# A change to a kernel

A Trainium2 kernel in Tile for eight cores. Each change is traced through the code before it is run; then its result is given, and at the end why.

## The reference

~~~python
import numpy as np
import jax
import jax.numpy as jnp
def _softmax(x, axis=-1):
    return jax.nn.softmax(x, axis=axis)
def _gelu(x):
    return jax.nn.gelu(x, approximate=True)
def _silu(x):
    return jax.nn.silu(x)
def _sigmoid(x):
    return jax.nn.sigmoid(x)
def _layernorm(x, axis=-1, eps=1e-05):
    m = jnp.mean(x, axis=axis, keepdims=True)
    v = jnp.var(x, axis=axis, keepdims=True)
    return (x - m) / jnp.sqrt(v + eps)
def _scatter_add(tgt, idx, src, axis=0):
    return tgt.at[idx].add(src)
def _segment_sum(src, seg, n):
    return jax.ops.segment_sum(src, seg, n)
kernel_name = 'mk_xattn_ffn_d1_seqx_r8_828e6c'
def setup_float32(seed: int=0):
    np.random.seed(seed)
    _w = jnp.asarray
    def _rec_inputs():
        import jax
        import jax.numpy as jnp
        _rk = jax.random.key(0)
        x = 7.22e-05 + 1 * jax.random.normal(jax.random.fold_in(_rk, 1), (64, 128, 128), jnp.float32)
        _lenS = 128 - jax.random.randint(jax.random.fold_in(_rk, 7), (64,), 0, max(1, 128 // 4) + 1, jnp.int32)
        _lenS2 = 77 - jax.random.randint(jax.random.fold_in(_rk, 8), (64,), 0, max(1, 77 // 4) + 1, jnp.int32)
        _ctx_768P = jax.random.normal(jax.random.fold_in(_rk, 11), (64, 16, 96), jnp.float32)
        _ctx_768c = jax.random.dirichlet(jax.random.fold_in(_rk, 511), 0.3 * jnp.ones((16,), jnp.float32), (64, 77))
        _ctx_768t = jnp.einsum('bsk,bkd->bsd', _ctx_768c, _ctx_768P)
        _ctx_768t = _ctx_768t * jax.lax.rsqrt(jnp.mean(jnp.square(_ctx_768t)) + 1e-12) * 0.953939
        ctx_768 = 2.09791e-05 + 1.00001 * (_ctx_768t + 0.3 * jax.random.normal(jax.random.fold_in(_rk, 611), (64, 77, 96), jnp.float32))
        return (x, ctx_768)
    x, ctx_768 = _rec_inputs()
    def _L0_xattn_setup():
        import jax, jax.numpy as jnp
        import numpy as np
        NUM_HEADS = 16
        key = jax.random.key(0)
        ks = jax.random.split(key, 8)
        dim, cond_dim = (128, 96)
        B, N, condN = (4, 256, 128)
        s = lambda k, shp, fan: jax.random.normal(k, shp, dtype=jnp.float32) * fan ** (-0.5)
        return {'x': jax.random.normal(ks[0], (B, N, dim), dtype=jnp.float32), 'cond': jax.random.normal(ks[1], (B, condN, cond_dim), dtype=jnp.float32), 'q_w': s(ks[2], (dim, dim), dim), 'q_b': jnp.zeros((dim,), jnp.float32), 'kv_w': s(ks[3], (cond_dim, 2 * dim), cond_dim), 'kv_b': jnp.zeros((2 * dim,), jnp.float32), 'proj_w': s(ks[4], (dim, dim), dim), 'proj_b': jnp.zeros((dim,), jnp.float32)}
    _L0_xattn_all = _L0_xattn_setup()
    _L0_xattn_in = {k: v for k, v in _L0_xattn_all.items() if k in ('q_w', 'q_b', 'kv_w', 'kv_b', 'proj_w', 'proj_b')}
    del _L0_xattn_all
    def _L0_ffn_setup():
        import jax, jax.numpy as jnp
        import numpy as np
        E = 8
        K = 2
        D = 128
        H = 4 * D
        EPS = 1e-05
        TEMP = 1.5
        key = jax.random.key(0)
        ks = jax.random.split(key, 6)
        B, T = (2, 256)
        x = jax.random.normal(ks[0], (B, T, D), dtype=jnp.float32)
        gamma = jnp.ones((D,), dtype=jnp.float32)
        beta = jnp.zeros((D,), dtype=jnp.float32)
        router_w = jax.random.normal(ks[1], (E, D), dtype=jnp.float32) * 0.02
        W1 = jax.random.normal(ks[2], (E, D, H), dtype=jnp.float32) * 0.02
        W2 = jax.random.normal(ks[3], (E, H, D), dtype=jnp.float32) * 0.02
        return {'x': x, 'gamma': gamma, 'beta': beta, 'router_w': router_w, 'W1': W1, 'W2': W2}
    _L0_ffn_all = _L0_ffn_setup()
    _L0_ffn_in = {k: v for k, v in _L0_ffn_all.items() if k in ('gamma', 'beta', 'router_w', 'W1', 'W2')}
    del _L0_ffn_all
    return {'x': x, 'ctx_768': ctx_768, 'L0_xattn_q_w': _L0_xattn_in['q_w'], 'L0_xattn_q_b': _L0_xattn_in['q_b'], 'L0_xattn_kv_w': _L0_xattn_in['kv_w'], 'L0_xattn_kv_b': _L0_xattn_in['kv_b'], 'L0_xattn_proj_w': _L0_xattn_in['proj_w'], 'L0_xattn_proj_b': _L0_xattn_in['proj_b'], 'L0_ffn_gamma': _L0_ffn_in['gamma'], 'L0_ffn_beta': _L0_ffn_in['beta'], 'L0_ffn_router_w': _L0_ffn_in['router_w'], 'L0_ffn_W1': _L0_ffn_in['W1'], 'L0_ffn_W2': _L0_ffn_in['W2']}
def reference_float32(x, ctx_768, L0_xattn_q_w, L0_xattn_q_b, L0_xattn_kv_w, L0_xattn_kv_b, L0_xattn_proj_w, L0_xattn_proj_b, L0_ffn_gamma, L0_ffn_beta, L0_ffn_router_w, L0_ffn_W1, L0_ffn_W2):
    import jax
    import jax.numpy as jnp
    def _L0_xattn_ref(x, cond, q_w, q_b, kv_w, kv_b, proj_w, proj_b):
        import jax, jax.numpy as jnp
        import numpy as np
        NUM_HEADS = 16
        B, N, C = x.shape
        condN = cond.shape[1]
        H = NUM_HEADS
        hd = C // H
        scale = hd ** (-0.5)
        q = (x @ q_w + q_b).reshape(B, N, H, hd).transpose(0, 2, 1, 3)
        kv = (cond @ kv_w + kv_b).reshape(B, condN, 2, H, hd)
        k = kv[:, :, 0].transpose(0, 2, 1, 3)
        v = kv[:, :, 1].transpose(0, 2, 1, 3)
        attn = jnp.einsum('bhnd,bhmd->bhnm', q * scale, k)
        attn = jax.nn.softmax(attn, axis=-1)
        out = jnp.einsum('bhnm,bhmd->bhnd', attn, v)
        out = out.transpose(0, 2, 1, 3).reshape(B, N, C)
        return out @ proj_w + proj_b
    def _L0_ffn_ref(x, gamma, beta, router_w, W1, W2):
        import jax, jax.numpy as jnp
        import numpy as np
        E = 8
        K = 2
        D = 128
        H = 4 * D
        EPS = 1e-05
        TEMP = 1.5
        res = x
        mu = jnp.mean(x, axis=-1, keepdims=True)
        var = jnp.mean(jnp.square(x - mu), axis=-1, keepdims=True)
        xn = (x - mu) * jax.lax.rsqrt(var + EPS) * gamma + beta
        logits = jnp.einsum('btd,ed->bte', xn, router_w)
        probs = jax.nn.softmax(logits / TEMP, axis=-1)
        w, idx = jax.lax.top_k(probs, K)
        wdense = jnp.sum(jax.nn.one_hot(idx, E, dtype=w.dtype) * w[..., None], axis=-2)
        h = jax.nn.silu(jnp.einsum('btd,edf->betf', xn, W1))
        y = jnp.einsum('betf,efd->betd', h, W2)
        out = jnp.einsum('bte,betd->btd', wdense, y)
        return out + res
    x = x + _L0_xattn_ref(_layernorm(x, axis=-1), ctx_768, L0_xattn_q_w, L0_xattn_q_b, L0_xattn_kv_w, L0_xattn_kv_b, L0_xattn_proj_w, L0_xattn_proj_b)
    x = x + _L0_ffn_ref(_layernorm(x, axis=-1), L0_ffn_gamma, L0_ffn_beta, L0_ffn_router_w, L0_ffn_W1, L0_ffn_W2)
    return x
_drawn_inputs = setup_float32
def setup_float32(seed=0):
    import zlib
    import numpy as np
    out = dict(_drawn_inputs(seed))
    spreads = {'L0_xattn_q_b': (0.0, 0.347),
     'L0_xattn_kv_b': (0.0, 0.1),
     'L0_xattn_proj_b': (0.0, 0.1),
     'L0_ffn_gamma': (1.0, 0.6),
     'L0_ffn_beta': (0.0, 0.8)}
    factors = {'L0_ffn_router_w': 8.0, 'L0_ffn_W1': 8.0, 'L0_ffn_W2': 8.0}
    for name, (base, spread) in spreads.items():
        noise = np.random.default_rng([zlib.crc32(name.encode()), seed]).standard_normal(out[name].shape)
        drawn = base * np.exp(spread * noise) if base else spread * noise
        out[name] = jnp.asarray(drawn.astype(out[name].dtype))
    for name, factor in factors.items():
        out[name] = (out[name] * factor).astype(out[name].dtype)
    return out
def setup_inputs():
    return {k: jnp.asarray(v).astype(jnp.bfloat16) for k, v in setup_float32(0).items()}
def reference(**inputs):
    out = reference_float32(**{k: v.astype(jnp.float32) for k, v in inputs.items()})
    return jax.tree.map(lambda v: v.astype(jnp.bfloat16), out)
~~~

## The kernel

This version passes the check below.

~~~python
import numpy as np
import ml_dtypes
from concourse import mybir, bass
from concourse.libnrt import PhysicalAddress, logical_to_physical_core_id
from concourse.kernels.custom_comms.operand import get_peer_info
SH = ("core_a", "core_b", "hbm")
def input_shard_spec():
    return {"x": (SH, None, None), "ctx_768": (SH, None, None)}
def route_to_rank0(arm, rank):
    base = arm.logical - arm.logical % 8
    src, dst = (PhysicalAddress.from_phys(logical_to_physical_core_id(base + r, arm.node_id_4, trn_type="TRN2"),
                                          node_id=arm.node_id_4) for r in (rank, 0))
    return get_peer_info(src, dst)
def kernel(tc, ins, outs):
    nc = tc.nc
    bf = mybir.dt.bfloat16
    f32 = mybir.dt.float32
    AF = mybir.ActivationFunctionType
    OP = mybir.AluOpType
    AX = mybir.AxisListType
    x, ctx = ins["x"], ins["ctx_768"]
    out = outs[0]
    B, N, D, M, C, H, E, F = 8, 128, 128, 77, 96, 16, 8, 512
    scale = 8.0 ** -0.5
    mk_d = nc.inline_tensor(np.eye(128).astype(ml_dtypes.bfloat16))
    mf_d = nc.inline_tensor(np.eye(128, dtype=np.float32))
    from contextlib import ExitStack
    with ExitStack() as st:
        cp = st.enter_context(tc.sbuf_pool(name="cp", bufs=1))
        wk = st.enter_context(tc.sbuf_pool(name="wk", bufs=2))
        ps = st.enter_context(tc.psum_pool(name="ps", bufs=1))
        ET = mybir.EngineType
        st.enter_context(tc.manual_schedule(engines={ET.PE, ET.Activation, ET.DVE, ET.Pool, ET.SP}))
        def pA(name):
            return ps.tile([128, 2, 512], f32, name=name, tag="A", bufs=3)
        def pS(name, tag, dt=f32):
            return ps.tile([128, 512 if dt == f32 else 1024], dt, name=name, tag=tag, bufs=1)
        xs = cp.tile([128, B, D], bf, name="xs")
        cs = cp.tile([M, B, C], bf, name="cs")
        qw = cp.tile([D, D], bf, name="qw")
        kvw = cp.tile([C + 1, 2 * D], bf, name="kvw")
        cols = cp.tile([128, 3], bf, name="cols")
        idb = cp.tile([128, 128], bf, name="idb")[:]
        idf = cp.tile([128, 128], f32, name="idf")[:]
        qbr = cp.tile([1, D], bf, name="qbr")
        pb = cp.tile([128, D], bf, name="pb")
        pw = cp.tile([D, D], bf, name="pw")
        rw = cp.tile([E, D], bf, name="rw")
        w1 = cp.tile([D, E, F], bf, name="w1")
        w2 = cp.tile([128, E, 4, D], bf, name="w2")
        xr = x[:, :, :].rearrange("b n d -> n b d")
        cr = ctx[:, :, :].rearrange("b m c -> m b c")
        w1r = ins["L0_ffn_W1"][:, :, :].rearrange("e d f -> d e f")
        w2r = ins["L0_ffn_W2"][:, :, :].rearrange("e (c f) d -> f e c d", f=128)
        nc.sync.dma_start(out=xs[:, 0:2], in_=xr[:, 0:2])
        nc.scalar.dma_start(out=cs[:, 0:2], in_=cr[:, 0:2])
        nc.sync.dma_start(out=idb, in_=mk_d[:, :])
        nc.scalar.dma_start(out=kvw[0:C], in_=ins["L0_xattn_kv_w"][:, :])
        nc.sync.dma_start(out=qw[:], in_=ins["L0_xattn_q_w"][:, :])
        nc.gpsimd.dma_start(out=kvw[C:C + 1], in_=ins["L0_xattn_kv_b"][:].unsqueeze(0))
        nc.sync.dma_start(out=xs[:, 2:4], in_=xr[:, 2:4])
        nc.gpsimd.dma_start(out=qbr[:], in_=ins["L0_xattn_q_b"][:].unsqueeze(0))
        nc.sync.dma_start(out=cs[:, 2:8], in_=cr[:, 2:8])
        nc.sync.dma_start(out=xs[:, 4:8], in_=xr[:, 4:8])
        nc.sync.dma_start(out=idf, in_=mf_d[:, :])
        nc.sync.dma_start(out=pw[:], in_=ins["L0_xattn_proj_w"][:, :])
        nc.sync.dma_start(out=pb[:], in_=ins["L0_xattn_proj_b"][:].unsqueeze(0).to_broadcast([128, D]))
        nc.sync.dma_start(out=cols[:, 1:2], in_=ins["L0_ffn_gamma"][:].unsqueeze(1))
        nc.sync.dma_start(out=cols[:, 2:3], in_=ins["L0_ffn_beta"][:].unsqueeze(1))
        nc.sync.dma_start(out=rw[:], in_=ins["L0_ffn_router_w"][:, :])
        for e0 in range(0, E, 4):
            nc.sync.dma_start(out=w1[:, e0:e0 + 4], in_=w1r[:, e0:e0 + 4])
            for e in range(e0, e0 + 4):
                nc.sync.dma_start(out=w2[:, e], in_=w2r[:, e])
        nh = cp.tile([128, 8], f32, name="nh")
        nc.gpsimd.memset(nh[:], -0.5)
        dummy = cp.tile([128, 1], f32, name="dummy")
        nc.scalar.activation(dummy[:], nh[:, 0:1], AF.Exp)
        mx = cp.tile([128, 3, 2, 4, 2, 16], bf, name="mx")
        qwp = cp.tile([D, 2, 4, 2, 16], bf, name="qwp")
        qbp = cp.tile([1, 2, 4, 2, 16], bf, name="qbp")
        one = cp.tile([1, 1], bf, name="one")
        ctxT = cp.tile([C + 1, B * M], bf, name="ctxT")
        v9 = cp.tile([M, B, H, 9], bf, name="v9")
        qbs = cp.tile([128, 2], f32, name="qbs")
        colf = cp.tile([128, 2], f32, name="colf")
        gam, bet = colf[:, 0:1], colf[:, 1:2]
        rwT = cp.tile([D, E], bf, name="rwT")
        xb = cp.tile([128, B, D], f32, name="xb")
        st1 = cp.tile([128, B, 6], f32, name="st1")
        mv1 = cp.tile([128, B, 2], f32, name="mv1")
        r1 = cp.tile([128, B], f32, name="r1")
        xn = cp.tile([128, B, D], bf, name="xn")
        xnT = cp.tile([D, B * N], bf, name="xnT")
        qT = cp.tile([128, 2, B * N], bf, name="qT")
        kb = cp.tile([128, B, 4, M], bf, name="kb")
        kwm = cp.tile([C + 1, 4, D], bf, name="kwm")
        nc.vector.memset(kwm[:], 0.0)
        for j in range(2):
            nc.vector.memset(kwm[C:C + 1].rearrange("c (s j) (g k) -> c s j g k", j=2, k=32)[:, :, j, :, 16 * j + 8], 1.0)
        nc.vector.memset(ctxT[C:C + 1, :], 1.0)
        nc.vector.memset(qwp[:], 0.0)
        nc.vector.memset(qbp[:], 0.0)
        nc.vector.memset(one[:], 1.0)
        nc.vector.memset(v9[:, :, :, 8:9], 1.0)
        nc.vector.memset(mx[:], 0.0)
        def q_pad(dst, src, eng):
            for k in range(2):
                eng.tensor_copy(dst[:, k, :, :, 0:8], src[:].rearrange("d (g s j k) -> d s g j k", g=4, s=2, j=2)[:, k])
        def kwm_build():
            for j in range(4):
                src = kvw[:, 0:D].rearrange("c (g k) -> c g k", g=4)[:, :, 8 * j:8 * j + 8]
                dst = kwm[:, j].rearrange("c (g k) -> c g k", g=4)[:, :, 16 * (j % 2):16 * (j % 2) + 8]
                nc.scalar.copy(dst, src)
        def ln_stats(b0, b1):
            for b in range(b0, b1):
                nc.vector.bn_stats(st1[:, b], xs[:, b])
            for b in range(b0, b1):
                nc.vector.bn_aggr(mv1[:, b], st1[:, b])
            nc.vector.tensor_scalar(r1[:, b0:b1], mv1[:, b0:b1, 1], 1e-5, None, op0=OP.add)
            nc.gpsimd.tensor_tensor(r1[:, b0:b1], r1[:, b0:b1], nh[:, 0:b1 - b0], op=OP.pow)
        def ln_apply(b0, b1, eng):
            for b in range(b0, b1):
                eng.tensor_scalar(xn[:, b], xs[:, b], mv1[:, b, 0:1], r1[:, b:b + 1], op0=OP.subtract, op1=OP.mult)
        def q_t(b0, b1, tag):
            tp = pS("tp", tag, bf)
            for b in range(b0, b1):
                nc.tensor.transpose(tp[:, (b - b0) * 128:(b - b0 + 1) * 128], xn[:, b], idb)
            nc.scalar.copy(xnT[:, b0 * 128:b1 * 128], tp[:, 0:(b1 - b0) * 128])
        def q_bias(tag):
            qbt = pS("qbt", tag)
            for k in range(2):
                nc.tensor.matmul(qbt[:, k:k + 1], lhsT=qbp[:, k].rearrange("o g j k -> o (g j k)"), rhs=one[:], start=True, stop=True)
            nc.vector.tensor_scalar(qbs[:], qbt[:, 0:2], scale, None, op0=OP.mult)
        def q_mm(b0, b1, tag):
            w = (b1 - b0) * 128
            if tag == "A":
                o = [pA("qp")[:, 0, 0:w], pS("qp", "M")[:, 0:w]]
            else:
                t = pS("qp", tag)
                o = [t[:, k * w:(k + 1) * w] for k in range(2)]
            for k in range(2):
                nc.tensor.matmul(o[k], lhsT=qwp[:, k].rearrange("d g j k -> d (g j k)"), rhs=xnT[:, b0 * 128:b1 * 128], start=True, stop=True)
            for k in range(2):
                dst = qT[:, k, b0 * 128:b1 * 128]
                if tag == "A" and k == 1:
                    nc.vector.tensor_scalar(dst, o[k], scale, qbs[:, k:k + 1], op0=OP.mult, op1=OP.add)
                else:
                    nc.scalar.activation(dst, o[k], AF.Identity, bias=qbs[:, k:k + 1], scale=scale)
        def c_t(b0, b1, tag, copy):
            ctp = pS("ctp", tag, bf)
            for b in range(b0, b1):
                nc.tensor.transpose(ctp[0:C, (b - b0) * 78:(b - b0) * 78 + M], cs[:, b], idb[0:M, 0:M])
            copy(ctxT[0:C, b0 * M:b1 * M].rearrange("c (b m) -> c b m", m=M),
                 ctp[0:C, 0:78 * (b1 - b0)].rearrange("c (b m) -> c b m", m=78)[:, :, 0:M])
        def k_mm(b0, b1, copy, js=(0, 2)):
            w = (b1 - b0) * M
            for j0 in js:
                kp = pA("kp")
                for j in range(2):
                    nc.tensor.matmul(kp[:, j, 0:w], lhsT=kwm[:, j0 + j], rhs=ctxT[:, b0 * M:b1 * M], start=True, stop=True)
                copy(kb[:, b0:b1, j0:j0 + 2].rearrange("p b j m -> p j b m"), kp[:, :, 0:w].rearrange("p j (b m) -> p j b m", m=M))
        def k_mm1(b0, b1, j, tag):
            w = (b1 - b0) * M
            kp = pS("kp1", tag)
            nc.tensor.matmul(kp[:, 0:w], lhsT=kwm[:, j], rhs=ctxT[:, b0 * M:b1 * M], start=True, stop=True)
            nc.scalar.copy(kb[:, b0:b1, j], kp[:, 0:w].rearrange("p (b m) -> p b m", m=M))
        def v_mm(b0, b1, tag):
            vp = pS("vp", tag)
            for b in range(b0, b1):
                nc.tensor.matmul(vp[0:M, (b - b0) * 128:(b - b0 + 1) * 128], lhsT=ctxT[:, b * M:(b + 1) * M],
                                 rhs=kvw[:, D:2 * D], start=True, stop=True)
            nc.scalar.copy(v9[:, b0:b1, :, 0:8], vp[0:M, 0:(b1 - b0) * 128].rearrange("m (b h d) -> m b h d", h=H, d=8))
        x1 = cp.tile([128, B, D], f32, name="x1")
        st2 = cp.tile([128, B, 6], f32, name="st2")
        mv2 = cp.tile([128, B, 2], f32, name="mv2")
        va = cp.tile([128, 4, 2, 2], f32, name="va")
        ra = cp.tile([128, 4, 2, 2], f32, name="ra")
        zs = cp.tile([128, B, D], f32, name="zs")
        nm2 = cp.tile([128, 4, 2], f32, name="nm2")
        mr = cp.tile([128, 4, 2], f32, name="mr")
        res = cp.tile([128, B, D], f32, name="res")
        nbf = cp.tile([D, B * N], bf, name="nbf")
        lg = cp.tile([128, B, E], f32, name="lg")
        S_of, nm_of, P_of, O_of, on_of, ot_of, nf_of = {}, {}, {}, {}, {}, {}, {}
        def s_mm(b, u):
            S = pA("S")
            S_of[b, u] = S
            for k in range(2):
                for gg in range(2):
                    g = 2 * u + gg
                    nc.tensor.matmul(S[:, gg, k * 2 * M:(k + 1) * 2 * M], lhsT=qT[32 * g:32 * g + 32, k, b * 128:(b + 1) * 128],
                                     rhs=kb[32 * g:32 * g + 32, b, 2 * k:2 * k + 2].rearrange("p j m -> p (j m)"), start=True, stop=True)
        def s_max(b, u):
            S = S_of[b, u]
            nc.vector.tensor_reduce(mx[:, b % 3, :, 2 * u:2 * u + 2, :, 8].rearrange("p s g j -> p g s j"), S[:, :, 0:4 * M].rearrange("p g (s j m) -> p g s j m", s=2, m=M),
                                    op=OP.max, axis=AX.X, negate=True)
        def nm_t(b):
            S = S_of[b, 1]
            for k in range(2):
                nc.tensor.matmul(S[:, k, 320:448], lhsT=mx[:, b % 3, k].rearrange("p g j k -> p (g j k)"), rhs=idb,
                                 start=True, stop=True)
        def nm_add(b):
            qa = wk.tile([128, 2, 128], bf, name="qa")
            nc.vector.tensor_tensor(qa[:], S_of[b, 1][:, :, 320:448], qT[:, :, b * 128:(b + 1) * 128], op=OP.add)
            nm_of[b] = qa
        def t_mm(b, u):
            T = pA("T")
            qa = nm_of[b]
            for j in range(4):
                for gg in range(2):
                    g = 2 * u + gg
                    nc.tensor.matmul(T[0:M, gg, j * 128:(j + 1) * 128], lhsT=kb[32 * g:32 * g + 32, b, j],
                                     rhs=qa[32 * g:32 * g + 32, j // 2], start=True, stop=True)
            P = wk.tile([M, 2, 512], bf, name="P", bufs=3)
            nc.scalar.activation(P[:], T[0:M], AF.Exp)
            P_of[b, u] = P
        def pv(b, u):
            if b % 2 == 0 and u == 0:
                O_of[b // 2] = pS("O", "O")
            O, P = O_of[b // 2], P_of[b, u]
            for gg in range(2):
                for j in range(4):
                    h = (2 * u + gg) * 4 + j
                    c0 = (b % 2) * 144 + h * 9
                    nc.tensor.matmul(O[:, c0:c0 + 9], lhsT=P[:, gg, j * 128:(j + 1) * 128], rhs=v9[:, b, h],
                                     start=True, stop=True)
        def norm(p):
            Ov = O_of[p][:, 0:288].rearrange("p (h d) -> p h d", d=9)
            rec = wk.tile([128, 2 * H, 1], f32, name="rec")
            nc.vector.reciprocal(rec[:], Ov[:, :, 8:9])
            on = wk.tile([128, 2 * H, 8], bf, name="on")
            nc.vector.tensor_tensor(on[:], Ov[:, :, 0:8], rec[:].to_broadcast([128, 2 * H, 8]), op=OP.mult)
            on_of[p] = on
        def o_t(p, z_of=None):
            tl = pS("otp", "M")
            if z_of is not None:
                z_mm(z_of, tl, 256)
            on = on_of[p][:].rearrange("p h d -> p (h d)")
            for i in range(2):
                nc.tensor.matmul(tl[:, i * 128:(i + 1) * 128], lhsT=on[:, i * 128:(i + 1) * 128], rhs=idb, start=True, stop=True)
            ot = wk.tile([128, 256], bf, name="ot")
            (nc.scalar.copy if p < 3 else nc.vector.tensor_copy)(ot[:], tl[:, 0:256])
            ot_of[p] = ot
            if z_of is not None:
                z_out(z_of, tl, 256)
        def proj(p, z_of=None):
            pr = slice(2 * p, 2 * p + 2)
            pp = pS("pp", "M")
            if z_of is not None:
                z_mm(z_of, pp, 256)
            for i in range(2):
                nc.tensor.matmul(pp[:, i * 128:(i + 1) * 128], lhsT=ot_of[p][:, i * 128:(i + 1) * 128], rhs=pw[:], start=True, stop=True)
            nc.vector.tensor_tensor(x1[:, pr], pp[:, 0:256].rearrange("p (b d) -> p b d", d=D), xb[:, pr], op=OP.add)
            return pp
        def stat2(p):
            for b in (2 * p, 2 * p + 1):
                nc.vector.bn_stats(st2[:, b], x1[:, b])
            for b in (2 * p, 2 * p + 1):
                nc.vector.bn_aggr(mv2[:, b], st2[:, b])
        def rstd2(p):
            pr = slice(2 * p, 2 * p + 2)
            nc.vector.tensor_scalar(va[:, p, :, 0], mv2[:, pr, 1], 1e-5, None, op0=OP.add)
            nc.vector.tensor_scalar(va[:, p, :, 1], mv2[:, pr, 1], 1.0 + 1e-5, 1e-10, op0=OP.mult, op1=OP.add)
            nc.gpsimd.tensor_tensor(ra[:, p].rearrange("p b k -> p (b k)"), va[:, p].rearrange("p b k -> p (b k)"), nh[:, 0:4], op=OP.pow)
            if p < 1:
                nc.gpsimd.tensor_tensor(nm2[:, p], mv2[:, pr, 0], ra[:, p, :, 1], op=OP.mult)
                nc.gpsimd.tensor_scalar(nm2[:, p], nm2[:, p], -1.0, None, op0=OP.mult)
            nc.gpsimd.tensor_tensor(mr[:, p], mv2[:, pr, 0], ra[:, p, :, 0], op=OP.mult)
            nc.gpsimd.tensor_scalar(ra[:, p, :, 0], ra[:, p, :, 0], 1.0, None, op0=OP.add)
            for i in range(2):
                b = 2 * p + i
                nc.gpsimd.tensor_scalar(res[:, b], x1[:, b], ra[:, p, i, 0:1], mr[:, p, i:i + 1], op0=OP.mult, op1=OP.subtract)
        def zscale(p):
            for i in range(2):
                b = 2 * p + i
                if p < 1:
                    nc.scalar.activation(zs[:, b], x1[:, b], AF.Identity, bias=nm2[:, p, i:i + 1], scale=ra[:, p, i, 1:2])
                else:
                    nc.vector.tensor_scalar(zs[:, b], x1[:, b], mv2[:, b, 0:1], ra[:, p, i, 1:2], op0=OP.subtract, op1=OP.mult)
        def z_mm(p, tl, c0):
            for i in range(2):
                nc.tensor.transpose(tl[:, c0 + i * 128:c0 + (i + 1) * 128], zs[:, 2 * p + i], idf)
        def z_out(p, tl, c0):
            nf = wk.tile([128, 256], f32, name="nf")
            nc.vector.tensor_scalar(nf[:], tl[:, c0:c0 + 256], gam, bet, op0=OP.mult, op1=OP.add)
            hi = nbf[:, p * 256:(p + 1) * 256]
            nc.vector.tensor_copy(hi, nf[:])
            lo = wk.tile([128, 256], bf, name="lo")
            nc.gpsimd.tensor_tensor(lo[:], nf[:], hi, op=OP.subtract)
            lo_of[p] = lo
        lo_of = {}
        m8 = cp.tile([128, B, 8], f32, name="m8")
        def logit(p, c0=0, z_of=None):
            tl = pS("lp", "M")
            if z_of is not None:
                z_mm(z_of, tl, 256)
            for i in range(2):
                o = tl[:, c0 + i * E:c0 + (i + 1) * E]
                b = 2 * p + i
                nc.tensor.matmul(o, lhsT=nbf[:, b * 128:(b + 1) * 128], rhs=rwT[:], start=True, stop=False)
                nc.tensor.matmul(o, lhsT=lo_of[p][:, i * 128:(i + 1) * 128], rhs=rwT[:], start=False, stop=True)
            nc.vector.tensor_copy(lg[:, 2 * p:2 * p + 2], tl[:, c0:c0 + 2 * E].rearrange("p (b e) -> p b e", e=E))
            for b in (2 * p, 2 * p + 1):
                nc.vector.max(m8[:, b], lg[:, b])
            if z_of is not None:
                z_out(z_of, tl, 256)
        le = cp.tile([128, B, E], f32, name="le")
        lt = cp.tile([128, 4, E], f32, name="lt")
        sm = cp.tile([128, B, 1], f32, name="sm")
        sel = cp.tile([128, B, E], f32, name="sel")
        wd = cp.tile([128, B, E], f32, name="wd")
        def router_e(g):
            q = slice(4 * g, 4 * g + 4)
            nc.vector.tensor_tensor(le[:, q], lg[:, q], m8[:, q, 0:1].to_broadcast([128, 4, E]), op=OP.subtract)
            nc.scalar.activation(le[:, q], le[:, q], AF.Tanh, scale=0.5 / 1.5)
        def router_w(g):
            q = slice(4 * g, 4 * g + 4)
            nc.vector.tensor_scalar(lt[:], le[:, q], -1.0, 1.0, op0=OP.mult, op1=OP.add)
            nc.vector.reciprocal(lt[:], lt[:])
            nc.vector.scalar_tensor_tensor(le[:, q], le[:, q], 1.0, lt[:], op0=OP.add, op1=OP.mult)
            nc.vector.tensor_tensor(sel[:, q], lg[:, q], m8[:, q, 1:2].to_broadcast([128, 4, E]), op=OP.is_ge)
            nc.vector.tensor_reduce(sm[:, q], le[:, q], op=OP.add, axis=AX.X)
            nc.vector.reciprocal(sm[:, q], sm[:, q])
            nc.vector.tensor_tensor(sel[:, q], sel[:, q], sm[:, q].to_broadcast([128, 4, E]), op=OP.mult)
            nc.vector.tensor_tensor(wd[:, q], le[:, q], sel[:, q], op=OP.mult)
        every = cp.tile([128, B, 8, D], bf, name="every")
        yb = cp.tile([128, B, D], bf, name="yb")
        hs_of = {}
        groups = [(0, 4), (4, 7), (7, 8)]
        def mm1(g, e, c2s=(0, 1)):
            b0, b1 = groups[g]
            w = (b1 - b0) * 128
            if 0 in c2s:
                hs_of[g, e] = wk.tile([128, 4, 512], bf, name="hs", bufs=3)
            hs = hs_of[g, e]
            rhs = nbf[:, b0 * 128:b1 * 128]
            if w == 128:
                hp = pA("hp")
                for c in range(4):
                    nc.tensor.matmul(hp[:, 0, c * 128:(c + 1) * 128], lhsT=w1[:, e, c * 128:(c + 1) * 128], rhs=rhs, start=True, stop=True)
                nc.scalar.activation(hs[:, :, 0:128], hp[:, 0].rearrange("p (c n) -> p c n", c=4), AF.Silu)
                return
            for c2 in c2s:
                hp = pA("hp")
                for c in range(2):
                    nc.tensor.matmul(hp[:, c, 0:w], lhsT=w1[:, e, (2 * c2 + c) * 128:(2 * c2 + c + 1) * 128], rhs=rhs, start=True, stop=True)
                nc.scalar.activation(hs[:, 2 * c2:2 * c2 + 2, 0:w], hp[:, :, 0:w], AF.Silu)
        def mm2(g, e, tag=None):
            b0, b1 = groups[g]
            hs = hs_of[g, e]
            yp = pS("yp", tag or "OM"[e % 2])
            for t in range(b1 - b0):
                for c in range(4):
                    nc.tensor.matmul(yp[:, t * 128:(t + 1) * 128], lhsT=hs[:, c, t * 128:(t + 1) * 128], rhs=w2[:, e, c],
                                     start=(c == 0), stop=(c == 3))
            for t in range(b1 - b0):
                b = b0 + t
                o = res[:, b] if e < E - 1 else yb[:, b]
                nc.vector.scalar_tensor_tensor(o, yp[:, t * 128:(t + 1) * 128], wd[:, b, e:e + 1], res[:, b], op0=OP.mult, op1=OP.add)
        ov = out[:, :, :].rearrange("(r b) n d -> b n r d", r=8)
        def finish(k, b0, b1):
            dst = every[:, b0:b1]
            for arm in tc.SwitchCoreId([ET.Pool], n=256):
                rank = arm.logical % 8
                peer = route_to_rank0(arm, rank)
                for b in range(b0, b1):
                    cc.remote_dma(every[:, b, rank], yb[:, b], remote_sem=cc.sems[k], pid=peer.peer_pid,
                                  routing_id=peer.peer_routing_id, dma_engine_mask=peer.peer_dma_mask)
                if rank == 0:
                    inc = sum(route_to_rank0(arm, r).peer_dma_mask.bit_count() for r in range(8)) * (b1 - b0)
                    cc.wait_inc(cc.sems[k], inc, acquire=[dst])
            for b in range(b0, b1):
                nc.sync.dma_start(out=ov[b], in_=every[:, b])
        V, S, G = nc.vector.tensor_copy, nc.scalar.copy, nc.gpsimd
        G.memset(every[:, 0:2], 0.0)
        ln_stats(0, 2)
        kwm_build()
        c_t(0, 2, "O", V)
        q_pad(qwp, qw, nc.vector)
        q_pad(qbp, qbr, G)
        ln_apply(0, 2, nc.vector)
        q_bias("O")
        k_mm(0, 2, V)
        q_t(0, 2, "M")
        c_t(2, 8, "O", S)
        ln_stats(2, 4)
        q_mm(0, 2, "A")
        G.memset(every[:, 2:4], 0.0)
        s_mm(0, 0)
        s_mm(0, 1)
        ln_apply(2, 4, G)
        s_max(0, 0)
        s_max(0, 1)
        v_mm(0, 2, "M")
        k_mm(2, 8, S, (0,))
        k_mm1(2, 8, 2, "O")
        k_mm1(2, 8, 3, "M")
        nm_t(0)
        nm_add(0)
        s_mm(1, 0)
        s_max(1, 0)
        G.tensor_copy(colf[:], cols[:, 1:3])
        G.memset(every[:, 4:6], 0.0)
        for b in range(B + 1):
            odd = b % 2 == 1
            if b < B:
                t_mm(b, 0)
            if b + 1 < B:
                s_mm(b + 1, 1)
            if b == 0:
                q_t(2, 4, "M")
            if b > 0:
                pv(b - 1, 1)
            if b + 1 < B:
                s_max(b + 1, 1)
            if b == 0:
                q_mm(2, 4, "M")
                ln_stats(4, 6)
                ln_apply(4, 6, G)
            if b == 1:
                q_t(4, 6, "M")
                G.tensor_tensor(xb[:], xs[:], pb[:].unsqueeze(1).to_broadcast([128, B, D]), op=OP.add)
            if b == 2:
                v_mm(5, 8, "M")
            if b == 4:
                q_mm(6, 8, "M")
            if not odd and b >= 2:
                norm(b // 2 - 1)
            if odd and b >= 3:
                pp = proj((b - 3) // 2, 1 if b == 7 else None)
            if b == 5:
                zscale(0)
            if b == 7:
                z_out(1, pp, 256)
            if b < B:
                t_mm(b, 1)
            if b + 1 < B:
                nm_t(b + 1)
                nm_add(b + 1)
            if b + 2 < B:
                s_mm(b + 2, 0)
            if b < B:
                pv(b, 0)
            if b + 2 < B:
                s_max(b + 2, 0)
            if b == 0:
                v_mm(2, 5, "M")
            if b == 1:
                q_mm(4, 6, "M")
                ln_stats(6, 8)
                ln_apply(6, 8, G)
                G.memset(every[:, 6:8], 0.0)
            if 2 <= b < 8 and not odd:
                o_t(b // 2 - 1)
            if b == 3:
                q_t(6, 8, "M")
            if b == 5:
                tl = pS("ztp", "M")
                z_mm(0, tl, 0)
                nc.tensor.matmul(tl[:, 256:256 + E], lhsT=rw[:], rhs=idb[0:E, 0:E], start=True, stop=True)
                nc.vector.tensor_copy(rwT[:], tl[:, 256:256 + E])
                z_out(0, tl, 0)
            if odd and b >= 3:
                stat2((b - 3) // 2)
                rstd2((b - 3) // 2)
            if b == 6:
                zscale(1)
            if b == 7:
                logit(0)
                mm1(0, 0, (0,))
                logit(1)
                mm1(0, 0, (1,))
                router_e(0)
        cc = st.enter_context(tc.collective(replica_groups=[list(range(8))], shared_outs=[every[:]], sems=3))
        mm1(0, 1, (0,))
        zscale(2)
        router_w(0)
        o_t(3)
        mm1(0, 1, (1,))
        mm2(0, 0, "O")
        mm1(0, 2)
        mm2(0, 1, "M")
        mm1(0, 3)
        mm2(0, 2, "O")
        mm1(0, 4)
        pp = proj(3, 2)
        mm2(0, 3, "O")
        z_out(2, pp, 256)
        stat2(3)
        rstd2(3)
        mm1(0, 5)
        mm2(0, 4, "O")
        zscale(3)
        mm1(0, 6)
        mm2(0, 5, "M")
        mm1(0, 7)
        logit(2, 0, z_of=3)
        mm2(0, 6, "O")
        mm1(1, 0)
        logit(3)
        router_e(1)
        router_w(1)
        mm2(0, 7, "O")
        finish(0, 0, 4)
        for e in range(1, E):
            mm1(1, e)
            mm2(1, e - 1)
        mm1(2, 0)
        mm2(1, 7)
        finish(1, 4, 7)
        for e in range(1, E):
            mm1(2, e)
            mm2(2, e - 1)
        mm2(2, 7)
        finish(2, 7, 8)
~~~

## The check

Each version is built for the chip and then run in the instruction-level simulator with its race detector on. The run must end, and the outputs must be finite and agree with the reference within bounds. A version can fail by a data race, a semaphore race, a deadlock, NaN or inf, wrong values, a read of memory that it has not written, or a refusal by the build. The simulator fills memory that was never written with NaN and refuses most reads of bytes that still belong to an earlier tile. Tile gives a tile its slot at its first write; tiles of one tag take their slots in the order in which the code first writes them, while other ready work may be reordered; a deadlock over slots is found when the kernel is built.

## Change 1, to the kernel above

~~~diff
--- before.py
+++ after.py
@@ -256,10 +256,10 @@
         def stat2(p):
             for b in (2 * p, 2 * p + 1):
                 nc.vector.bn_stats(st2[:, b], x1[:, b])
+        def rstd2(p):
+            pr = slice(2 * p, 2 * p + 2)
             for b in (2 * p, 2 * p + 1):
                 nc.vector.bn_aggr(mv2[:, b], st2[:, b])
-        def rstd2(p):
-            pr = slice(2 * p, 2 * p + 2)
             nc.vector.tensor_scalar(va[:, p, :, 0], mv2[:, pr, 1], 1e-5, None, op0=OP.add)
             nc.vector.tensor_scalar(va[:, p, :, 1], mv2[:, pr, 1], 1.0 + 1e-5, 1e-10, op0=OP.mult, op1=OP.add)
             nc.gpsimd.tensor_tensor(ra[:, p].rearrange("p b k -> p (b k)"), va[:, p].rearrange("p b k -> p (b k)"), nh[:, 0:4], op=OP.pow)
@@ -283,9 +283,12 @@
                 nc.tensor.transpose(tl[:, c0 + i * 128:c0 + (i + 1) * 128], zs[:, 2 * p + i], idf)
         def z_out(p, tl, c0):
             nf = wk.tile([128, 256], f32, name="nf")
-            nc.vector.tensor_scalar(nf[:], tl[:, c0:c0 + 256], gam, bet, op0=OP.mult, op1=OP.add)
+            if p < 1:
+                nc.scalar.activation(nf[:], tl[:, c0:c0 + 256], AF.Identity, bias=bet, scale=gam)
+            else:
+                nc.vector.tensor_scalar(nf[:], tl[:, c0:c0 + 256], gam, bet, op0=OP.mult, op1=OP.add)
             hi = nbf[:, p * 256:(p + 1) * 256]
-            nc.vector.tensor_copy(hi, nf[:])
+            (nc.gpsimd if p < 1 else nc.vector).tensor_copy(hi, nf[:])
             lo = wk.tile([128, 256], bf, name="lo")
             nc.gpsimd.tensor_tensor(lo[:], nf[:], hi, op=OP.subtract)
             lo_of[p] = lo
@@ -324,7 +327,7 @@
             nc.vector.reciprocal(sm[:, q], sm[:, q])
             nc.vector.tensor_tensor(sel[:, q], sel[:, q], sm[:, q].to_broadcast([128, 4, E]), op=OP.mult)
             nc.vector.tensor_tensor(wd[:, q], le[:, q], sel[:, q], op=OP.mult)
-        every = cp.tile([128, B, 8, D], bf, name="every")
+        every = nc.dram_tensor("every", [8, B, N, D], bf)
         yb = cp.tile([128, B, D], bf, name="yb")
         hs_of = {}
         groups = [(0, 4), (4, 7), (7, 8)]
@@ -332,7 +335,7 @@
             b0, b1 = groups[g]
             w = (b1 - b0) * 128
             if 0 in c2s:
-                hs_of[g, e] = wk.tile([128, 4, 512], bf, name="hs", bufs=3)
+                hs_of[g, e] = wk.tile([128, 4, 512], bf, name="hs", bufs=4)
             hs = hs_of[g, e]
             rhs = nbf[:, b0 * 128:b1 * 128]
             if w == 128:
@@ -346,6 +349,15 @@
                 for c in range(2):
                     nc.tensor.matmul(hp[:, c, 0:w], lhsT=w1[:, e, (2 * c2 + c) * 128:(2 * c2 + c + 1) * 128], rhs=rhs, start=True, stop=True)
                 nc.scalar.activation(hs[:, 2 * c2:2 * c2 + 2, 0:w], hp[:, :, 0:w], AF.Silu)
+        def mm1_first():
+            hs = hs_of[0, 0] = wk.tile([128, 4, 512], bf, name="hs", bufs=4)
+            hps = [pA("hp") for _ in range(2)]
+            for p in range(2):
+                for c in range(4):
+                    nc.tensor.matmul(hps[c // 2][:, c % 2, p * 256:(p + 1) * 256], lhsT=w1[:, 0, c * 128:(c + 1) * 128],
+                                     rhs=nbf[:, p * 256:(p + 1) * 256], start=True, stop=True)
+            for c2 in range(2):
+                nc.scalar.activation(hs[:, 2 * c2:2 * c2 + 2], hps[c2][:], AF.Silu)
         def mm2(g, e, tag=None):
             b0, b1 = groups[g]
             hs = hs_of[g, e]
@@ -358,35 +370,33 @@
                 b = b0 + t
                 o = res[:, b] if e < E - 1 else yb[:, b]
                 nc.vector.scalar_tensor_tensor(o, yp[:, t * 128:(t + 1) * 128], wd[:, b, e:e + 1], res[:, b], op0=OP.mult, op1=OP.add)
-        ov = out[:, :, :].rearrange("(r b) n d -> b n r d", r=8)
+        ov = out[:, :, :].rearrange("(r b) n d -> r b (n d)", r=8)
         def finish(k, b0, b1):
             dst = every[:, b0:b1]
             for arm in tc.SwitchCoreId([ET.Pool], n=256):
                 rank = arm.logical % 8
                 peer = route_to_rank0(arm, rank)
                 for b in range(b0, b1):
-                    cc.remote_dma(every[:, b, rank], yb[:, b], remote_sem=cc.sems[k], pid=peer.peer_pid,
+                    cc.remote_dma(every[rank, b], yb[:, b], remote_sem=cc.sems[k], pid=peer.peer_pid,
                                   routing_id=peer.peer_routing_id, dma_engine_mask=peer.peer_dma_mask)
                 if rank == 0:
                     inc = sum(route_to_rank0(arm, r).peer_dma_mask.bit_count() for r in range(8)) * (b1 - b0)
                     cc.wait_inc(cc.sems[k], inc, acquire=[dst])
             for b in range(b0, b1):
-                nc.sync.dma_start(out=ov[b], in_=every[:, b])
+                nc.sync.dma_start(out=ov[:, b], in_=every[:, b].rearrange("r n d -> r (n d)"))
         V, S, G = nc.vector.tensor_copy, nc.scalar.copy, nc.gpsimd
-        G.memset(every[:, 0:2], 0.0)
         ln_stats(0, 2)
         kwm_build()
         c_t(0, 2, "O", V)
         q_pad(qwp, qw, nc.vector)
         q_pad(qbp, qbr, G)
         ln_apply(0, 2, nc.vector)
-        q_bias("O")
         k_mm(0, 2, V)
         q_t(0, 2, "M")
+        q_bias("O")
         c_t(2, 8, "O", S)
         ln_stats(2, 4)
         q_mm(0, 2, "A")
-        G.memset(every[:, 2:4], 0.0)
         s_mm(0, 0)
         s_mm(0, 1)
         ln_apply(2, 4, G)
@@ -401,7 +411,6 @@
         s_mm(1, 0)
         s_max(1, 0)
         G.tensor_copy(colf[:], cols[:, 1:3])
-        G.memset(every[:, 4:6], 0.0)
         for b in range(B + 1):
             odd = b % 2 == 1
             if b < B:
@@ -422,9 +431,11 @@
                 q_t(4, 6, "M")
                 G.tensor_tensor(xb[:], xs[:], pb[:].unsqueeze(1).to_broadcast([128, B, D]), op=OP.add)
             if b == 2:
+                rp = pS("rp", "M")
+                nc.tensor.matmul(rp[:, 0:E], lhsT=rw[:], rhs=idb[0:E, 0:E], start=True, stop=True)
+                nc.scalar.copy(rwT[:], rp[:, 0:E])
+            if b == 4:
                 v_mm(5, 8, "M")
-            if b == 4:
-                q_mm(6, 8, "M")
             if not odd and b >= 2:
                 norm(b // 2 - 1)
             if odd and b >= 3:
@@ -438,6 +449,8 @@
             if b + 1 < B:
                 nm_t(b + 1)
                 nm_add(b + 1)
+            if 4 <= b < 8 and not odd:
+                rstd2(b // 2 - 2)
             if b + 2 < B:
                 s_mm(b + 2, 0)
             if b < B:
@@ -450,29 +463,28 @@
                 q_mm(4, 6, "M")
                 ln_stats(6, 8)
                 ln_apply(6, 8, G)
-                G.memset(every[:, 6:8], 0.0)
             if 2 <= b < 8 and not odd:
                 o_t(b // 2 - 1)
+            if b == 2:
+                q_t(6, 8, "M")
             if b == 3:
-                q_t(6, 8, "M")
+                q_mm(6, 8, "M")
             if b == 5:
                 tl = pS("ztp", "M")
                 z_mm(0, tl, 0)
-                nc.tensor.matmul(tl[:, 256:256 + E], lhsT=rw[:], rhs=idb[0:E, 0:E], start=True, stop=True)
-                nc.vector.tensor_copy(rwT[:], tl[:, 256:256 + E])
                 z_out(0, tl, 0)
             if odd and b >= 3:
                 stat2((b - 3) // 2)
-                rstd2((b - 3) // 2)
+            if b == 7:
+                rstd2(2)
             if b == 6:
                 zscale(1)
             if b == 7:
                 logit(0)
-                mm1(0, 0, (0,))
+                mm1_first()
                 logit(1)
-                mm1(0, 0, (1,))
                 router_e(0)
-        cc = st.enter_context(tc.collective(replica_groups=[list(range(8))], shared_outs=[every[:]], sems=3))
+        cc = st.enter_context(tc.collective(replica_groups=[list(range(8))], shared_outs=[every[:, :, :, :]], sems=3))
         mm1(0, 1, (0,))
         zscale(2)
         router_w(0)
@@ -480,37 +492,39 @@
         mm1(0, 1, (1,))
         mm2(0, 0, "O")
         mm1(0, 2)
-        mm2(0, 1, "M")
+        pp = proj(3, 2)
+        mm2(0, 1, "O")
+        z_out(2, pp, 256)
+        stat2(3)
+        rstd2(3)
         mm1(0, 3)
         mm2(0, 2, "O")
         mm1(0, 4)
-        pp = proj(3, 2)
-        mm2(0, 3, "O")
-        z_out(2, pp, 256)
-        stat2(3)
-        rstd2(3)
+        mm2(0, 3, "M")
+        zscale(3)
         mm1(0, 5)
         mm2(0, 4, "O")
-        zscale(3)
         mm1(0, 6)
-        mm2(0, 5, "M")
+        logit(2, 0, z_of=3)
+        mm2(0, 5, "O")
         mm1(0, 7)
-        logit(2, 0, z_of=3)
-        mm2(0, 6, "O")
-        mm1(1, 0)
         logit(3)
         router_e(1)
+        mm2(0, 6, "O")
         router_w(1)
-        mm2(0, 7, "O")
+        mm1(1, 0)
+        mm2(0, 7, "M")
         finish(0, 0, 4)
         for e in range(1, E):
             mm1(1, e)
             mm2(1, e - 1)
         mm1(2, 0)
+        mm1(2, 1)
         mm2(1, 7)
         finish(1, 4, 7)
-        for e in range(1, E):
+        for e in range(2, E):
             mm1(2, e)
-            mm2(2, e - 1)
+            mm2(2, e - 2)
+        mm2(2, 6)
         mm2(2, 7)
         finish(2, 7, 8)
~~~

### Trace

1. The diff, in order.
- `stat2`/`rstd2`: both `bn_aggr` calls move into `rstd2`; touches `mv2`.
- `z_out`: for p = 0 the affine moves to ScalarE and the bf16 copy to GpSimd; touches PSUM tag M, `nf`, `nbf`.
- `every`: SBUF `[128, B, 8, D]` becomes a DRAM tensor `[8, B, N, D]`; four memsets go; `finish`, `ov` and `shared_outs` are re-indexed.
- `hs`: 3 slots become 4. `mm1_first` replaces `mm1(0, 0)` and holds two A tiles.
- `q_bias` goes after `q_t(0, 2)`; the `rwT` build goes to b=2; `v_mm(5, 8)` to b=4; `q_t(6, 8)` to b=2; `q_mm(6, 8)` to b=3; `rstd2` to b=4, b=6, b=7.
- The tail order and the O/M tags of `mm2` change; `mm1(2, 1)` runs one step earlier.

2. Are the statistics written before use? `stat2(0)` runs at b=3 and `rstd2(4//2-2)` = `rstd2(0)` at b=4; `zscale(0)` at b=5 follows. `stat2(1)` is at b=5, `rstd2(1)` at b=6 before `zscale(1)` in the same trip. `stat2(2)` at b=7 is followed by `rstd2(2)`, and `zscale(2)` comes after the loop. `rstd2(3)` follows `stat2(3)`. Each p runs once; b=8 is excluded by `b < 8`. `mv2[:, b]` is filled inside `rstd2` before the `va` lines, so this closes.

3. Is `z_out(0)` legal? `nc.scalar.activation(nf[:], tl[...], AF.Identity, bias=bet, scale=gam)` reads f32 PSUM, with `[128, 1]` f32 pointers in `colf`, filled before the loop. The Trainium skill's ScalarE page gives `func(scale * in + bias)`, the same affine. The GpSimd copy reads `nf` and writes `nbf`, both SBUF, so the rule that GpSimd cannot touch PSUM is kept. The `lo` subtraction on the same engine reads `hi` elementwise, same partitions. Closed.

4. Does the earlier work of the loop find its inputs?
- `q_bias("O")` sits between `c_t(0, 2, "O")` and `c_t(2, 8, "O")`; `qbs` is written before `q_mm(0, 2, "A")`.
- `xn` for 6 and 7 comes from `ln_apply(6, 8, G)` at b=1; `q_t(6, 8)` at b=2 follows. `q_mm(6, 8)` at b=3 fills `qT` before `s_mm(6, 0)` at b=4.
- `v_mm(5, 8)` at b=4 precedes `pv(5, 0)` at b=5; `ctxT` is complete from `c_t(2, 8)`.
- `rwT` is written at b=2 and first read by `logit(0)` at b=7; `rw` and `idb` come by DMA.

5. Can tag M (one bank, one slot) deadlock? First writes: b=2 `rp`, `otp`, `tp`; b=3 `pp`, `qp`; b=4 `vp`, `otp`; b=5 `pp`, `ztp`; b=6 `otp`; b=7 `pp`, `lp`, `lp`; then `otp`, `pp`, `yp` of `mm2(0, 3)`, `lp`, `lp`, `yp` of `mm2(0, 7)`. Each owner's last reader is issued before the next owner's first write. For `pp` at b=7, `z_out(1, pp, 256)` precedes `logit(0)`. In the tail `pp` from `proj(3, 2)` lives across `mm2(0, 1, "O")`, which uses the other bank, and `z_out(2, pp, 256)` follows before `mm2(0, 3, "M")`. Closed.

6. Is `mm1_first` sound? `hps[c // 2][:, c % 2, p * 256:(p + 1) * 256]` writes one bank per c; c=0 takes columns 0–255 at p=0 and 256–511 at p=1. The second `start=True` in a bank clears bits, not data, by the Trainium skill's PSUM page, and no matmul accumulates later. `nbf` 0–511 is complete, since `z_out(0)` is at b=5 and `z_out(1)` earlier in b=7. Two of three A slots are needed; b=7 has only its T tiles before, freed by `Exp`. Silu over `hps[c2][:]` writes `[128, 2, 512]`, matching `hs[:, 2 * c2:2 * c2 + 2]`.

7. Tail and `hs` slots. `zscale(2)` and `o_t(3)` precede `proj(3, 2)`; `rstd2(3)` precedes `zscale(3)`, which precedes `logit(2, 0, z_of=3)`; that call makes `lo_of[3]` and the last `nbf` columns before `logit(3)` and `mm1(1, 0)`. `router_w(1)` precedes every `mm2(1, e)`. Last group: after `mm1(2, 1)` the live `hs` are (1,7), (2,0), (2,1). At e=2 (2,0), (2,1), (2,2) live, then `mm2(2, 0)`; at e=7 `mm2(2, 5)`, then 6 and 7. Every product is used once, within four slots. Two `lo` slots: the fourth is written after `logit(1)` read the second. For space, `every` frees 16 KiB per partition and `hs` adds 4 KiB.

8. Do shapes fit in the new gather? `every[rank, b]` is `[128, 128]`, as is `yb[:, b]`. `ov[:, b]` is `[8, 16384]`, and `every[:, b].rearrange("r n d -> r (n d)")` the same; row r, b goes to batch 8r+b. `inc` sums rank mask bits times b1-b0, unchanged: 4, 3 and 1 blocks on separate semaphores.

9. Is the read of `every` on rank 0 ordered? `acquire=[dst]` with `dst = every[:, b0:b1]` covers what the following sync DMAs read, and the three b ranges are disjoint. The skill's DMA page makes the semaphore write strongly ordered behind each engine's data, HBM destinations included. How the wait builder treats a DRAM view is not printed; `shared_outs=[every[:, :, :, :]]` registers it.

10. Who writes `every` on ranks 1 to 7? The memsets did, and now nobody does: all remote writes go to rank 0 by `route_to_rank0`, while the copy to `out` runs on every rank outside the switch. Those ranks copy DRAM bytes that nothing wrote. Does that reach the checked output? With the memsets their `out` held zeros, which could not agree with the reference, so the passing result rests on rank 0's copy. On rank 0 all eight rows for each b are written before the read. A plain DMA moves bytes without arithmetic. Whether the simulator objects to the unwritten DRAM read on the idle ranks is not settled by the printed lines, so a risk of G or E stays.

11. Weighing. Orders, slots, banks and shapes close. The riskiest access is the sync DMA from `every` in DRAM: closed for rank 0 by `cc.wait_inc(cc.sems[k], inc, acquire=[dst])`, and left harmless on the others only if their output is not examined, which the earlier zeros suggest. The forecast is a pass, with an unwritten DRAM read as the main alternative.

Verdict before the run: it passes the check (chance of passing: 68 in 100).

### Result

The version produced NaN or inf.

~~~text
concourse.bass_interp.WorkerFailure: Worker process crashed during simulation: 2 (exit code 1), 5 (exit code 1), 7 (exit code 1)
Worker 2 raised bass_rust.NonfiniteError: every has 131072 nan elements, 100%
(The other workers' errors are in this exception's `raised`, and on stderr.)
~~~

## Trying a fix

Step 10 found it: `every` is unwritten on ranks 1 to 7. Workers 2, 5 and 7 crashed; worker 2's line counts 131072 = 8·128·128 elements, one `every[:, b]` block read by `finish`. Zeros must return before `tc.collective`, as the removed memsets stood, now by DMA.

~~~diff
--- before.py
+++ after.py
@@ -386,4 +386,8 @@
                 nc.sync.dma_start(out=ov[:, b], in_=every[:, b].rearrange("r n d -> r (n d)"))
         V, S, G = nc.vector.tensor_copy, nc.scalar.copy, nc.gpsimd
+        zero = cp.tile([128, 8, D], bf, name="zero")
+        G.memset(zero[:], 0.0)
+        for b in range(B):
+            nc.sync.dma_start(out=every[:, b].rearrange("r n d -> n r d"), in_=zero[:])
         ln_stats(0, 2)
         kwm_build()
~~~

Eight DMAs of `[128, 8, 128]` cover all of `every` on each core, so the idle ranks copy zeros as before the change. The tile takes 2 KiB of the net 12 KiB freed. The new risk is the order of these DRAM writes before the peers' writes into rank 0: it rests on `shared_outs` making the collective's opening wait for them, as it did for the memsets. A later fault hidden by the crash is also possible. Chance of passing: 77 in 100.

The patched version passed the check.

The run confirms that the zero fill closes the NaN read and that, in the simulator, the fill races with none of the remote writes into rank 0. It was not run on a chip. The patch only quiets the check: the idle ranks still copy values of no use, at the price of a 2 KiB tile and eight DMAs per core. The copy at the end of `finish` could instead be kept to rank 0, which leaves `out` unwritten elsewhere; that was not tried.

## Why change 1 failed

The deciding rule comes from the stated check: memory never written holds NaN, and a version fails by NaN or by such a read. The trace left open whether idle ranks count; the run shows that they do.

In the first kernel the four `G.memset(every[...], 0.0)` lines protected this read, because the copy to `out` stands after the switch and runs on every rank.

On a chip only the checker objects: rank 0 receives all eight rows before its copy, and the other ranks copied meaningless zeros in the passing kernel too.

The trace in hindsight. Step 10 found the place and then let it go. It said that the read of unwritten DRAM on the idle ranks "is not settled by the printed lines" and leaned on "A plain DMA moves bytes without arithmetic". The check as printed covers it, and rank 0's good rows do not help the other cores.

Step 11 carried the error on by calling the access harmless if those outputs are not examined. The deleted memsets were themselves the clue, since they wrote values that could reach no correct output.

Step 5's list of M owners began at b=2 and skipped the owners before the loop and those of b=0 and b=1, where `q_t`, `q_mm` and `v_mm` also use the tag; those calls are unchanged. It also stopped at `mm2(0, 7)`, though every odd `e` of groups 1 and 2 takes the tag; their order on it is unchanged too.

Step 9 judged the wait for rank 0 alone. The arms of the other ranks announce no count, and the join pads theirs up to rank 0's, so the copy after the switch goes ahead on those ranks with nothing landed in `every`.

To carry over. When a change removes the zero fill of a buffer that only one rank receives into, list which ranks still read it; a copy outside the rank switch reads it on all eight, and unwritten bytes are NaN in the simulator.
